# A change to a kernel

A Trainium2 kernel in Tile for eight cores. Each change is traced through the code before it is run; then its result is given, and at the end why.

## The inputs

From the reference program:

~~~python
kernel_name = 'mk_prb_d1_jaxref_r8_d83dfd'
_drawn_inputs = setup_float32
def setup_float32(seed: int=0):
    np.random.seed(seed)
    _w = jnp.asarray
    def _L0_attn_setup():
        import jax, jax.numpy as jnp
        import numpy as np
        H = 32
        G = 8
        D = 128
        HID = 512
        THETA = 10000.0
        def _rope(x, pos):
            half = D // 2
            inv_freq = 1.0 / THETA ** (jnp.arange(0, half, dtype=jnp.float32) / half)
            ang = pos[:, None].astype(jnp.float32) * inv_freq[None, :]
            cos = jnp.cos(ang)[None, None]
            sin = jnp.sin(ang)[None, None]
            x1, x2 = (x[..., :half], x[..., half:])
            return jnp.concatenate([x1 * cos - x2 * sin, x1 * sin + x2 * cos], axis=-1)
        key = jax.random.key(0)
        ks = jax.random.split(key, 9)
        s = 0.02
        return {'hidden_states': jax.random.normal(ks[0], (1, 256, HID), jnp.float32), 'Wq': jax.random.normal(ks[1], (HID, H * D), jnp.float32) * s, 'bq': jnp.zeros((H * D,), jnp.float32), 'Wk': jax.random.normal(ks[2], (HID, G * D), jnp.float32) * s, 'bk': jnp.zeros((G * D,), jnp.float32), 'Wv': jax.random.normal(ks[3], (HID, G * D), jnp.float32) * s, 'bv': jnp.zeros((G * D,), jnp.float32), 'Wo': jax.random.normal(ks[4], (H * D, HID), jnp.float32) * s, 'bo': jnp.zeros((HID,), jnp.float32)}
    _L0_attn_in = _L0_attn_setup()
    def _L0_ffn_setup():
        import jax, jax.numpy as jnp
        import numpy as np
        ALPHA = 32
        R = 16
        SCALING = ALPHA / R
        key = jax.random.key(0)
        k1, k2, k3, k4 = jax.random.split(key, 4)
        B_, S, D = (4, 256, 512)
        H, r, O = (8, R, 512)
        x = jax.random.normal(k1, (B_, S, D), dtype=jnp.float32)
        A = jax.random.normal(k2, (H, r, D), dtype=jnp.float32) * 0.02
        Bm = jax.random.normal(k3, (H, O, r), dtype=jnp.float32) * 0.02
        Wr = jax.random.normal(k4, (H, D), dtype=jnp.float32) * 0.02
        br = jnp.zeros((H,), dtype=jnp.float32)
        return {'x': x, 'A': A, 'B': Bm, 'Wr': Wr, 'br': br}
    _L0_ffn_in = _L0_ffn_setup()
    _d = {'L0_attn_hidden_states': _L0_attn_in['hidden_states'], 'L0_attn_Wq': _L0_attn_in['Wq'], 'L0_attn_bq': _L0_attn_in['bq'], 'L0_attn_Wk': _L0_attn_in['Wk'], 'L0_attn_bk': _L0_attn_in['bk'], 'L0_attn_Wv': _L0_attn_in['Wv'], 'L0_attn_bv': _L0_attn_in['bv'], 'L0_attn_Wo': _L0_attn_in['Wo'], 'L0_attn_bo': _L0_attn_in['bo'], 'L0_ffn_A': _L0_ffn_in['A'], 'L0_ffn_B': _L0_ffn_in['B'], 'L0_ffn_Wr': _L0_ffn_in['Wr'], 'L0_ffn_br': _L0_ffn_in['br']}
    _x0 = _d['L0_attn_hidden_states']
    _d['L0_attn_hidden_states'] = jax.random.normal(jax.random.fold_in(jax.random.key(0), 1), (1, 1024, 512), dtype=_x0.dtype)
    del _x0
    return _d
def setup_float32(seed=0):
    import zlib
    import numpy as np
    out = dict(_drawn_inputs(seed))
    spreads = {'L0_attn_bq': (0.0, 0.8),
     'L0_attn_bk': (0.0, 0.8),
     'L0_attn_bv': (0.0, 0.1),
     'L0_attn_bo': (0.0, 0.1),
     'L0_ffn_br': (0.0, 0.1)}
    factors = {'L0_attn_Wq': 6.127, 'L0_attn_Wk': 5.973}
    for name, (base, spread) in spreads.items():
        noise = np.random.default_rng([zlib.crc32(name.encode()), seed]).standard_normal(out[name].shape)
        drawn = base * np.exp(spread * noise) if base else spread * noise
        out[name] = jnp.asarray(drawn.astype(out[name].dtype))
    for name, factor in factors.items():
        out[name] = (out[name] * factor).astype(out[name].dtype)
    return out
def setup_inputs():
    return {k: jnp.asarray(v).astype(jnp.bfloat16) for k, v in setup_float32(0).items()}
~~~

## The kernel

This version passes the check below.

~~~python
import numpy as np
import ml_dtypes
from concourse import mybir, bass
F32 = mybir.dt.float32
BF = mybir.dt.bfloat16
ACT = mybir.ActivationFunctionType
ALU = mybir.AluOpType
AX = mybir.AxisListType
ALL = ("core_a", "core_b", "hbm")
GROUPS = [list(range(8))]
S = 1024
HID = 512
D = 128
H = 4
KT = HID // 128
NT = S // 128
CW = HID // 8
EPS = 1e-5
SAFE_LO = 1e-30
SAFE_HI = 1e30
MASKED = -3.0e38
def input_shard_spec():
    return {
        "L0_attn_Wq": (None, ALL),
        "L0_attn_bq": (ALL,),
        "L0_attn_Wk": (None, ALL),
        "L0_attn_bk": (ALL,),
        "L0_attn_Wv": (None, ALL),
        "L0_attn_bv": (ALL,),
        "L0_attn_Wo": (ALL, None),
        "L0_attn_bo": (ALL,),
        "L0_ffn_B": (None, ALL, None),
    }
def _tables():
    half = D // 2
    inv = (1.0 / 10000.0 ** (np.arange(half, dtype=np.float32) / half)).astype(np.float32)
    ang = inv[:, None] * np.arange(S, dtype=np.float32)[None, :]
    c, s = np.cos(ang), np.sin(ang)
    cos = np.concatenate([c, c], 0)
    sin = np.concatenate([s, -s], 0)
    return cos.astype(ml_dtypes.bfloat16), sin.astype(ml_dtypes.bfloat16)
def _consts():
    ident = np.eye(128, dtype=np.float32)
    return ident.astype(ml_dtypes.bfloat16)
def kernel(tc, ins, outs):
    nc = tc.nc
    x = ins["L0_attn_hidden_states"]
    out = outs[0]
    cos_np, sin_np = _tables()
    cos_d = nc.inline_tensor(cos_np, name="rope_cos")
    sin_d = nc.inline_tensor(sin_np, name="rope_sin")
    const_d = nc.inline_tensor(_consts(), name="pe_consts")
    pid = nc.sync.partition_id()
    with (
        tc.sbuf_pool(name="w", bufs=1) as wp,
        tc.sbuf_pool(name="st", bufs=2) as sp,
        tc.sbuf_pool(name="pp", bufs=24) as pp,
        tc.psum_pool(name="ps", bufs=3) as ps,
        tc.psum_pool(name="pm", bufs=3) as pm,
        tc.psum_pool(name="pc", bufs=1) as pc,
    ):
        warm = wp.tile([128, HID], BF, name="warm")
        nc.gpsimd.memset(warm[:], 0.0)
        epsc = wp.tile([128, 1], F32, name="epsc")
        nc.gpsimd.memset(epsc[:], EPS)
        wact = wp.tile([128, 1], F32, name="wact")
        nc.scalar.activation(wact[:], epsc[:], ACT.Abs_reciprocal_sqrt)
        v1 = wp.tile([128, NT, D + 1], BF, name="v1")
        nc.gpsimd.memset(v1[:, :, D:D + 1], 1.0)
        wps = ps.tile([128, HID], F32, name="wps", tag="s")
        def keep_warm(n):
            for _ in range(n):
                nc.tensor.matmul(wps[:], lhsT=warm[:, 0:128], rhs=warm[:], start=True, stop=True)
        cst = wp.tile([128, 128], BF, name="cst")
        ident = cst[:, 0:128]
        wk = wp.tile([128, KT, D], BF, name="wk")
        wv = wp.tile([128, KT, D], BF, name="wv")
        wq = wp.tile([128, KT, H * D], BF, name="wq")
        wo = wp.tile([128, H, HID], BF, name="wo")
        cos = wp.tile([128, S], BF, name="cos")
        sin = wp.tile([128, S], BF, name="sin")
        braw = wp.tile([8, D], BF, name="braw")
        xp = [wp.tile([128, 2, HID], BF, name=f"x{c}") for c in range(2)]
        xu = wp.tile([64, HID], BF, name="xu")
        xv2 = x[0].rearrange("(c t p) f -> c p t f", t=2, p=128)
        wqv = ins["L0_attn_Wq"][:, :].rearrange("(k p) n -> p k n", p=128)
        xo = wp.tile([128, NT, CW], BF, name="xo")
        a_raw = wp.tile([128, HID], BF, name="a_raw")
        wr_raw = wp.tile([8, HID], BF, name="wr_raw")
        b_raw = wp.tile([CW, 8, 16], BF, name="b_raw")
        bob = wp.tile([128, CW], BF, name="bob")
        brb = wp.tile([128, 8], BF, name="brb")
        def early_loads():
            nc.sync.dma_start(out=xp[0][:, 0], in_=xv2[0, :, 0])
            nc.scalar.dma_start(out=cst[:], in_=const_d[:, :])
            nc.sync.dma_start(out=xp[0][:, 1], in_=xv2[0, :, 1])
            nc.scalar.dma_start(out=wk[:], in_=ins["L0_attn_Wk"][:, :].rearrange("(k p) n -> p k n", p=128))
            nc.sync.dma_start(out=xp[1][:], in_=xv2[1])
            nc.sync.dma_start(out=wq[:, :, 0:256], in_=wqv[:, :, 0:256])
            nc.sync.dma_start(out=wq[:, :, 256:512], in_=wqv[:, :, 256:512])
            nc.gpsimd.dma_start(out=braw[4:5, :], in_=ins["L0_attn_bk"][:].rearrange("(h d) -> h d", d=D))
            nc.gpsimd.dma_start(out=braw[0:4, :], in_=ins["L0_attn_bq"][:].rearrange("(h d) -> h d", d=D))
            nc.gpsimd.dma_start(out=bvraw[:], in_=ins["L0_attn_bv"][:].rearrange("(h d) -> h d", d=D))
            nc.gpsimd.dma_start(out=a_raw[:], in_=ins["L0_ffn_A"][:, :, :].rearrange("h r d -> (h r) d"))
            nc.sync.dma_start(out=xu[:], in_=x[0, bass.ds(pid * 64 + 512, 64), :])
            nc.sync.dma_start(out=wv[:], in_=ins["L0_attn_Wv"][:, :].rearrange("(k p) n -> p k n", p=128))
            nc.sync.dma_start(out=cos[:], in_=cos_d[:, :])
            nc.sync.dma_start(out=sin[:], in_=sin_d[:, :])
        def late_loads():
            nc.sync.dma_start(out=wo[:], in_=ins["L0_attn_Wo"][:, :].rearrange("(h p) n -> p h n", p=128))
            nc.sync.dma_start(out=wr_raw[:], in_=ins["L0_ffn_Wr"][:, :])
            nc.sync.dma_start(out=b_raw[:], in_=ins["L0_ffn_B"][:, :, :].rearrange("h o r -> o h r"))
            nc.sync.dma_start(out=xo[:], in_=x[0].rearrange("(i p) f -> p i f", p=128)[:, :, bass.ds(pid * CW, CW)])
            nc.sync.dma_start(out=bob[:], in_=ins["L0_attn_bo"][:].partition_broadcast(128))
            nc.sync.dma_start(out=brb[:], in_=ins["L0_ffn_br"][:].partition_broadcast(128))
        bcol = wp.tile([128, 8], F32, name="bcol")
        bvcol = wp.tile([128, 1], F32, name="bvcol")
        bvraw = wp.tile([1, D], BF, name="bvraw")
        def bias_columns():
            bt = pm.tile([128, 8], BF, name="bt", tag="m")
            nc.tensor.transpose(bt[:, 0:5], braw[0:5, :], ident[0:5, 0:5])
            nc.scalar.activation(bcol[:, 0:5], bt[:, 0:5], ACT.Copy)
        def value_bias():
            bt = pm.tile([128, 8], BF, name="bt", tag="m")
            nc.tensor.transpose(bt[:, 0:1], bvraw[:], ident[0:1, 0:1])
            nc.vector.tensor_copy(bvcol[:], bt[:, 0:1])
        xns = {}
        xt = lambda t: xu[:] if t == "u" else xp[t // 2][:, t % 2, :]
        rows = lambda t: slice(0, 64) if t == "u" else slice(0, 128)
        xnTa = wp.tile([128, KT, S], BF, name="xnT")
        xnT = [xnTa[:, :, c * 256:c * 256 + 256] for c in range(4)]
        qkT = [wp.tile([128, H + 1, 256], BF, name=f"qkT{c}") for c in range(4)]
        lns = {}
        def bn(t):
            st = sp.tile([128, 6], F32, name="bst", tag="bst", bufs=5)
            nc.vector.bn_stats(st[rows(t)], xt(t))
            lns[t] = [st]
        def aggr(t):
            mv = sp.tile([128, 2], F32, name="mv", tag="mv", bufs=5)
            nc.vector.bn_aggr(mv[rows(t)], lns[t][0][rows(t)])
            rs = sp.tile([128, 1], F32, name="rs", tag="rs", bufs=5)
            nc.scalar.activation(rs[rows(t)], mv[rows(t), 1:2], ACT.Abs_reciprocal_sqrt, bias=epsc[rows(t)])
            lns[t] += [mv, rs]
        def norm(t):
            st, mv, rs = lns[t]
            xn = sp.tile([128, HID], BF, name="xn", tag="xn", bufs=5)
            nc.vector.tensor_scalar(xn[rows(t)], xt(t), mv[rows(t), 0:1], rs[rows(t)], op0=ALU.subtract, op1=ALU.mult)
            xns[t] = xn
        xuT = wp.tile([128, KT, 64], BF, name="xuT")
        def flip_upper():
            tp = pm.tile([128, KT, 64], BF, name="tu", tag="m")
            for k in range(KT):
                nc.tensor.transpose(tp[:, k, :], xns["u"][0:64, k * 128:(k + 1) * 128], ident[0:64, 0:64])
            nc.vector.tensor_copy(xuT[:], tp[:])
        def transpose_to(dst, xn, act=False, bank=None):
            if bank is None:
                tp = pm.tile([128, KT, 128], BF, name="tp", tag="m")
            else:
                tp = pc.tile([128, 2 * KT, 128], BF, name=f"tq{bank}", tag=f"c{bank}")[:, 0:KT]
            for k in range(KT):
                nc.tensor.transpose(tp[:, k, :], xn[:, k * 128:(k + 1) * 128], ident)
            if act:
                nc.scalar.activation(dst, tp[:], ACT.Copy)
            else:
                nc.vector.tensor_copy(dst, tp[:])
        def flip(t, xn, act):
            transpose_to(xnT[t // 2][:, :, (t % 2) * 128:(t % 2) * 128 + 128], xn, act, t % 2)
        groups = ((4, 0), (1, 2), (3,))
        rope_in = {}
        proj = {}
        def project_mm(c, gi, cols=slice(0, 256)):
            if c not in proj:
                proj[c] = [None] * 3, sp.tile([128, H + 1, 256], BF, name="qb", tag="qb", bufs=4)
            qs, qb = proj[c]
            if qs[gi] is None:
                if c == 3 and gi < 2:
                    qs[gi] = pc.tile([128, 2, 256], F32, name="q", tag=f"c{gi}")
                else:
                    qs[gi] = ps.tile([128, 2, 256], F32, name="q", tag="s")
            for n, u in enumerate(groups[gi]):
                w = wk if u == 4 else wq[:, :, u * D:(u + 1) * D]
                for k in range(KT):
                    nc.tensor.matmul(qs[gi][:, n, cols], lhsT=w[:, k, :], rhs=xnT[c][:, k, cols], start=k == 0, stop=k == KT - 1)
        def project_out_sb(c, gi):
            qs, qb = proj[c]
            for n, u in enumerate(groups[gi]):
                if c == 3 and gi > 0:
                    nc.vector.tensor_scalar(qb[:, u, :], qs[gi][:, n, :], bcol[:, u:u + 1], None, op0=ALU.add)
                else:
                    nc.scalar.activation(qb[:, u, :], qs[gi][:, n, :], ACT.Identity, bias=bcol[:, u:u + 1])
        def project_swap(c):
            qb = proj[c][1]
            sw = sp.tile([128, H + 1, 256], BF, name="sw", tag="sw", bufs=3)
            nc.sync.dma_start(out=sw[0:64], in_=qb[64:128])
            nc.sync.dma_start(out=sw[64:128], in_=qb[0:64])
            rope_in[c] = qb, sw
        def project(c, mid=None):
            for gi in range(3):
                project_mm(c, gi)
                project_out_sb(c, gi)
                if gi == 1 and mid:
                    mid()
            project_swap(c)
        def value_steps(c, act=False):
            vp = pm.tile([128, 2, D], F32, name="vp", tag="m")
            for a in range(2):
                for k in range(KT):
                    nc.tensor.matmul(vp[:, a], lhsT=xnT[c][:, k, a * 128:(a + 1) * 128], rhs=wv[:, k, :], start=k == 0, stop=k == KT - 1)
                if a == 0:
                    yield
            if act:
                nc.scalar.activation(v1[:, 2 * c:2 * c + 2, 0:D], vp[:], ACT.Copy)
            else:
                nc.vector.tensor_copy(v1[:, 2 * c:2 * c + 2, 0:D], vp[:])
        def value(c, act=False):
            for _ in value_steps(c, act):
                pass
        ropes = {}
        def rope_cos(c, eng):
            qb = proj[c][1]
            ra = sp.tile([128, H + 1, 256], BF, name="ra", tag="ra")
            eng.tensor_tensor(ra[:], qb[:], table(cos, c), op=ALU.mult)
            ropes[c] = ra
        rope_out = {}
        def rope_rb(c):
            rope_out[c] = sp.tile([128, H + 1, 256], BF, name="rb", tag="rb")
            nc.vector.tensor_tensor(rope_out[c][:], rope_in[c][1][:], table(sin, c), op=ALU.mult)
        def rope_add(c):
            nc.vector.tensor_tensor(qkT[c][:], ropes[c][:], rope_out[c][:], op=ALU.subtract)
        def rope_sin(c):
            rope_rb(c)
            rope_add(c)
        def table(t, c):
            return t[:, c * 256:c * 256 + 256].unsqueeze(1).to_broadcast([128, H + 1, 256])
        scale = 1.0 / float(np.sqrt(D))
        probs = {}
        rall = wp.tile([128, NT, 2, 2], F32, name="rall")
        def score(i, j):
            s = ps.tile([128, 512], F32, name="s", tag="s")
            nc.tensor.matmul(s[:], lhsT=qkT[j // 2][:, 4, (j % 2) * 128:(j % 2) * 128 + 128], rhs=qkT[i // 2][:, 0:4, (i % 2) * 128:(i % 2) * 128 + 128], start=True, stop=True)
            p = pp.tile([128, H, 128], BF, name="p", tag="p")
            nc.scalar.activation(p[:].rearrange("p h q -> p (h q)"), s[:], ACT.Exp, scale=scale)
            if j == i:
                nc.gpsimd.affine_select(out=p[:], in_=p[:], pattern=[[0, H], [1, 128]], base=0, channel_multiplier=-1, compare_op=ALU.is_ge, fill=0.0)
            probs[i, j] = p
        ctx = {}
        def pv(i, h, j):
            if h == 0 and j == 0:
                ctx[i] = [pc.tile([128, 2, 256], F32, name=f"c{b}", tag=f"c{b}")[:, :, 0:D + 1] for b in range(2)]
            if i == NT - 1 and h == 3 and j == 0:
                ctx["h3"] = ps.tile([128, 2, 256], F32, name="c3", tag="s")[:, 0, 0:D + 1]
            dst = ctx["h3"] if i == NT - 1 and h == 3 else ctx[i][h // 2][:, h % 2, :]
            nc.tensor.matmul(dst, lhsT=probs[i, j][:, h, :], rhs=v1[:, j, :], start=j == 0, stop=j == i)
        ctn = {}
        ctT = {}
        def normalise(i, b):
            c = ctx[i][b]
            r = rall[:, i, b]
            nc.vector.reciprocal(r, c[:, :, D])
            cn = sp.tile([128, 2, D], BF, name="cn", tag=f"cn{b}")
            nc.vector.tensor_tensor(cn[:], c[:, :, 0:D], r.unsqueeze(2).to_broadcast([128, 2, D]), op=ALU.mult)
            ctn[i, b] = cn
        def normalise_head(n):
            c = ctx[NT - 1][1][:, 0, :] if n == 0 else ctx["h3"]
            r = rall[:, NT - 1, 1, n:n + 1]
            nc.vector.reciprocal(r, c[:, D:D + 1])
            cn = sp.tile([128, D], BF, name="cnh", tag=f"cnh{n}")
            nc.vector.tensor_scalar(cn[:], c[:, 0:D], r, None, op0=ALU.mult)
            ctn["h", n] = cn
        def flip_head(n):
            tp = pm.tile([128, D], BF, name="ctp", tag="m")
            nc.tensor.transpose(tp[:], ctn["h", n][:], ident)
            ct = sp.tile([128, D], BF, name="cth", tag=f"cth{n}")
            nc.vector.tensor_scalar(ct[:], tp[:], bvcol[:], None, op0=ALU.add)
            ctT["h", n] = ct
        def flip_ctx(i, b):
            tp = pm.tile([128, 2, D], BF, name="ctp", tag="m")
            for n in range(2):
                nc.tensor.transpose(tp[:, n, :], ctn[i, b][:, n, :], ident)
            ct = sp.tile([128, 2, D], BF, name="ct", tag=f"ct{b}")
            nc.vector.tensor_scalar(ct[:], tp[:], bvcol[:], None, op0=ALU.add)
            ctT[i, b] = ct
        ops = {}
        def project_out(i, b):
            if b == 0:
                ops[i] = pm.tile([128, HID], F32, name="op", tag="m")
            for n in range(2):
                nc.tensor.matmul(ops[i][:], lhsT=ctT[i, b][:, n, :], rhs=wo[:, 2 * b + n, :], start=b == 0 and n == 0, stop=b == 1 and n == 1)
            if b == 1:
                part = sp.tile([128, HID], BF, name="part", tag="part", bufs=3)
                nc.scalar.activation(part[:], ops[i][:], ACT.Copy)
                send(i, part)
        xoT = wp.tile([128, KT, 128], BF, name="xoT")
        def ffn_rows():
            nc.sync.dma_start(out=xoT[:], in_=xnTa[:, :, bass.ds(pid * 128, 128)])
        xb = wp.tile([128, NT, CW], F32, name="xb")
        def ffn_a():
            nc.gpsimd.tensor_tensor(xb[:], xo[:], bob[:].unsqueeze(1).to_broadcast([128, NT, CW]), op=ALU.add)
            wt = pm.tile([128, KT, 8], BF, name="wt", tag="m")
            for k in range(KT):
                nc.tensor.transpose(wt[:, k, :], wr_raw[:, k * 128:(k + 1) * 128], ident[0:8, 0:8])
            wrT = wp.tile([128, KT, 8], BF, name="wrT")
            nc.vector.tensor_copy(wrT[:], wt[:])
            return wrT
        aT = wp.tile([128, KT, 128], BF, name="aT")
        def ffn_at():
            tp = pm.tile([128, KT, 128], BF, name="ta", tag="m")
            for k in range(KT):
                nc.tensor.transpose(tp[:, k, :], a_raw[:, k * 128:(k + 1) * 128], ident)
            return (tp,)
        def ffn_at_out(tp):
            nc.scalar.activation(aT[:], tp[:], ACT.Copy)
        def ffn_b():
            bt2 = pm.tile([128, CW], BF, name="bt2", tag="m")
            nc.tensor.transpose(bt2[:], b_raw[:].rearrange("p h r -> p (h r)"), ident[0:CW, 0:CW])
            bT = wp.tile([128, CW], BF, name="bT")
            nc.scalar.activation(bT[:], bt2[:], ACT.Copy)
            return bT
        def ffn_c(wrT):
            lo = pm.tile([128, 256], F32, name="lo", tag="m")
            for k in range(KT):
                nc.tensor.matmul(lo[:, 128:136], lhsT=xoT[:, k, :], rhs=wrT[:, k, :], start=k == 0, stop=k == KT - 1)
            for k in range(KT):
                nc.tensor.matmul(lo[:, 0:128], lhsT=xoT[:, k, :], rhs=aT[:, k, :], start=k == 0, stop=k == KT - 1)
            low = sp.tile([128, 136], F32, name="low", tag="low")
            nc.vector.tensor_copy(low[:], lo[:, 0:136])
            lg = sp.tile([128, 8], F32, name="lg", tag="lg")
            nc.vector.tensor_tensor(lg[:], low[:, 128:136], brb[:], op=ALU.add)
            mx = sp.tile([128, 1], F32, name="mx", tag="mx")
            nc.vector.tensor_reduce(mx[:], lg[:], AX.X, ALU.max, negate=True)
            ex = sp.tile([128, 8], F32, name="ex", tag="ex")
            sm = sp.tile([128, 1], F32, name="sm", tag="sm")
            nc.scalar.activation(ex[:], lg[:], ACT.Exp, bias=mx[:], accum_out=sm[:])
            return low, ex, sm
        def ffn_d(low, ex, sm):
            rc = sp.tile([128, 1], F32, name="rc", tag="rc")
            nc.vector.reciprocal(rc[:], sm[:])
            sc = sp.tile([128, 8], F32, name="sc", tag="sc")
            nc.vector.tensor_scalar(sc[:], ex[:], rc[:], 16.0, op0=ALU.mult, op1=ALU.mult)
            ls = sp.tile([128, 8, 16], BF, name="ls", tag="ls")
            nc.vector.tensor_tensor(ls[:], low[:, 0:128].rearrange("p (h r) -> p h r", h=8), sc[:].unsqueeze(2).to_broadcast([128, 8, 16]), op=ALU.mult)
            return ls
        recv = wp.tile([128, NT, 9, CW], BF, name="recv")
        spans = [(0, 3), (4, 5), (6, 6), (7, 7)]
        ow = [wp.tile([128, b - a + 1, CW], BF, name=f"o{n}") for n, (a, b) in enumerate(spans)]
        evs = [wp.tile([128, b - a + 1, 8, CW], BF, name=f"ev{n}") for n, (a, b) in enumerate(spans)]
        lsA = wp.tile([128, 8, 128], BF, name="lsA")
        votes = wp.tile([1, 8, NT * H], F32, name="votes")
        ones = wp.tile([128, 1], BF, name="ones")
        nc.gpsimd.memset(ones[:], 1.0)
        ov = out[0].rearrange("(i p) f -> p i f", p=128)
        with tc.collective(replica_groups=GROUPS, shared_outs=[recv[:, i, 0:8, :] for i in range(NT)] + [t[:] for t in evs + [lsA, votes]] + [xnTa[:, :, 512:1024]], sems=15) as cc:
            def exchange(src, dst, sem):
                inc = cc.remote_dma_broadcast_einops(dst, src, remote_sem=sem, rearrange="R p (S f) -> S p R f")
                cc.wait_inc(sem, inc, acquire=[dst])
            def send(i, part):
                exchange(part[:], recv[:, i, 0:8, :], cc.sems[i])
            def reduce(*tiles):
                for i in tiles:
                    n = next(n for n, (a, b) in enumerate(spans) if a <= i <= b)
                    with nc.allow_low_precision(reason="nine addends summed in float32, rounded once"):
                        nc.vector.tensor_reduce(ow[n][:, i - spans[n][0], :], recv[:, i].rearrange("p r f -> p f r"), AX.X, ALU.add)
            def allgather(src, dst, sem, pattern):
                inc = cc.remote_dma_broadcast_einops(dst[:], src, remote_sem=sem, repeat=pattern)
                cc.wait_inc(sem, inc, acquire=[dst[:]])
            def gather(n):
                allgather(ow[n][:], evs[n], cc.sems[9 + n], "R p i f -> S p i R f")
            def store(n):
                a, b = spans[n]
                nc.sync.dma_start(out=ov[:, a:b + 1, :], in_=evs[n][:].rearrange("p i r f -> p i (r f)"))
            def ffn_e(ls):
                lt = pm.tile([128, 128], BF, name="lt", tag="m")
                nc.tensor.transpose(lt[:], ls[:].rearrange("p h r -> p (h r)"), ident)
                lsT = wp.tile([128, 128], BF, name="lsT")
                nc.vector.tensor_copy(lsT[:], lt[:])
                allgather(lsT[:], lsA, cc.sems[8], "R p f -> S p R f")
            def ffn_f(bT):
                acc = pm.tile([128, NT, CW], F32, name="acc", tag="m")
                for i in range(NT):
                    nc.tensor.matmul(acc[:, i, :], lhsT=lsA[:, i, :], rhs=bT[:], start=True, stop=True)
                nc.vector.tensor_tensor(recv[:, :, 8, :], acc[:], xb[:], op=ALU.add)
            ffn = []
            hcol = [slice(0, 320), slice(320, 512)]
            extra = {}
            def attend(i):
                nxt = [(i + 2, i + 2)] + [(i + 2, j) for j in range(i + 2)] if i + 2 < NT else []
                pvs = [(h, j) for h in range(H) for j in range(i + 1)]
                half = len(pvs) // 2
                every = len(pvs) / max(len(nxt), 1)
                done = 0
                for n, (h, j) in enumerate(pvs):
                    while done < len(nxt) and n >= done * every:
                        score(*nxt[done])
                        done += 1
                    pv(i, h, j)
                    if n == half - 1:
                        normalise(i, 0)
                    if i < NT - 1 and n == len(pvs) - 1:
                        normalise(i, 1)
                    if i == NT - 1:
                        if n == 23:
                            normalise_head(0)
                        if n == 31:
                            normalise_head(1)
                        if n == 26:
                            flip_ctx(i, 0)
                        if n == 31:
                            flip_head(0)
                    if n == (half // 2 if i < 6 else half // 2 + 3):
                        flip_ctx(i - 1, 0)
                        flip_ctx(i - 1, 1)
                    if n == (half + half // 2 if i < NT - 1 else 23):
                        project_out(i - 1, 0)
                        project_out(i - 1, 1)
                    for f in extra.get((i, n * 8 // len(pvs)), ()) if n == 0 or n * 8 // len(pvs) != (n - 1) * 8 // len(pvs) else ():
                        f()
            with tc.manual_schedule():
                early_loads()
                keep_warm(5)
                bn(0)
                aggr(0)
                norm(0)
                bn(1)
                aggr(1)
                flip(0, xns[0], False)
                project_mm(0, 0, slice(0, 128))
                norm(1)
                flip(1, xns[1], True)
                for gi in range(1, 3):
                    project_mm(0, gi, slice(0, 128))
                bn(2)
                bn(3)
                aggr(2)
                aggr(3)
                norm(2)
                norm(3)
                bn("u")
                project_mm(0, 0, slice(128, 256))
                bias_columns()
                fa = ffn_at()
                project_out_sb(0, 0)
                flip(2, xns[2], False)
                aggr("u")
                project_mm(0, 1, slice(128, 256))
                project_out_sb(0, 1)
                flip(3, xns[3], False)
                norm("u")
                project_mm(0, 2, slice(128, 256))
                project_out_sb(0, 2)
                project_swap(0)
                value(0, True)
                ffn_at_out(*fa)
                project_mm(1, 0, slice(0, 128))
                flip_upper()
                project_mm(1, 0, slice(128, 256))
                project_out_sb(1, 0)
                allgather(xuT[:], xnTa[:, :, 512:1024].rearrange("p k (r c) -> p k r c", r=8), cc.sems[14], "R p k c -> S p k R c")
                rope_cos(0, nc.gpsimd)
                project_mm(1, 1)
                project_out_sb(1, 1)
                project_mm(1, 2)
                project_out_sb(1, 2)
                project_swap(1)
                value(1, True)
                value_bias()
                nc.scalar.activation(wact[:], epsc[:], ACT.Exp)
                late_loads()
                project_mm(2, 0)
                project_out_sb(2, 0)
                project_mm(2, 1)
                project_out_sb(2, 1)
                rope_sin(0)
                project_mm(2, 2)
                project_out_sb(2, 2)
                project_swap(2)
                rope_cos(1, nc.gpsimd)
                rope_cos(2, nc.gpsimd)
                value(2)
                rope_sin(1)
                project_mm(3, 0)
                project_out_sb(3, 0)
                score(0, 0)
                score(1, 1)
                score(1, 0)
                project_mm(3, 1)
                project_out_sb(3, 1)
                project_mm(3, 2)
                project_out_sb(3, 2)
                project_swap(3)
                ffn_rows()
                value(3)
                rope_rb(2)
                score(2, 2)
                score(2, 0)
                score(2, 1)
                for h in range(H):
                    pv(0, h, 0)
                    if h % 2:
                        normalise(0, h // 2)
                ffn.append(ffn_a())
                rope_add(2)
                extra[1, 2] = [lambda: rope_cos(3, nc.gpsimd)]
                extra[2, 2] = [lambda: ffn.append(ffn_b())]
                extra[2, 4] = [lambda: ffn.append(ffn_c(ffn[0]))]
                extra[2, 7] = [lambda: ffn.append(ffn_d(*ffn[2]))]
                extra[3, 1] = [lambda: rope_rb(3)]
                extra[3, 4] = [lambda: ffn_e(ffn[3])]
                extra[3, 6] = [lambda: rope_add(3)]
                extra[4, 5] = [lambda: ffn_f(ffn[1])]
                extra[5, 1] = [lambda: reduce(0, 1)]
                extra[5, 4] = [lambda: reduce(2, 3), lambda: gather(0), lambda: store(0)]
                extra[6, 4] = [lambda: reduce(4)]
                extra[7, 3] = [lambda: reduce(5), lambda: gather(1), lambda: store(1)]
                for i in range(1, 6):
                    attend(i)
                attend(6)
                attend(7)
                oph = [ps.tile([128, w], F32, name="oph", tag="s") for w in (320, 192)]
                cth = [ctT[7, 0][:, 0, :], ctT[7, 0][:, 1, :], ctT["h", 0][:]]
                for h in range(3):
                    if h == 2:
                        flip_head(1)
                    for n in range(2):
                        nc.tensor.matmul(oph[n][:], lhsT=cth[h], rhs=wo[:, h, hcol[n]], start=h == 0, stop=False)
                for n in range(2):
                    nc.tensor.matmul(oph[n][:], lhsT=ctT["h", 1][:], rhs=wo[:, 3, hcol[n]], start=False, stop=True)
                part7 = sp.tile([128, HID], BF, name="part7", tag="part7")
                nc.scalar.activation(part7[:, hcol[0]], oph[0][:], ACT.Copy)
                nc.vector.tensor_copy(part7[:, hcol[1]], oph[1][:])
                send(7, part7)
                reduce(6)
                inside = wp.tile([128, NT * H], F32, name="inside")
                rflat = rall[:].rearrange("p i b h -> p (i b h)")
                nc.vector.tensor_scalar(inside[:], rflat, SAFE_HI, None, op0=ALU.is_le)
                good = wp.tile([128, NT * H], BF, name="good")
                nc.vector.scalar_tensor_tensor(good[:], rflat, SAFE_LO, inside[:], op0=ALU.is_ge, op1=ALU.mult)
                total = pm.tile([1, NT * H], F32, name="total", tag="m")
                nc.tensor.matmul(total[:], lhsT=ones[:], rhs=good[:], start=True, stop=True)
                mine = wp.tile([1, NT * H], F32, name="mine")
                nc.scalar.activation(mine[:], total[:], ACT.Copy)
                allgather(mine[:], votes, cc.sems[13], "R p f -> S p R f")
                gather(2)
                reduce(7)
                gather(3)
                store(2)
                store(3)
                vsum = wp.tile([1, 1], F32, name="vsum")
                nc.vector.tensor_reduce(vsum[:], votes[:].rearrange("p r f -> p (r f)"), AX.X, ALU.add)
                bad = wp.tile([1, 1], mybir.dt.int32, name="bad")
                nc.vector.tensor_scalar(bad[:], vsum[:], 8.0 * 128 * NT * H - 0.5, None, op0=ALU.is_lt)
                flag = nc.values_load(bad[0:1, 0:1], min_val=0, max_val=1)
        with tc.If(flag != 0, preferred_fallthrough_block=False):
            partf = wp.tile([128, NT, HID], BF, name="partf")
            for i in range(NT):
                n = (i + 1) * 128
                opf = pc.tile([128, HID], F32, name="opf", tag="c1")
                for h in range(H):
                    sc = sp.tile([128, S], F32, name="sc_f", tag="sc_f")
                    for k0 in range(0, n, 256):
                        w = min(256, n - k0)
                        sf = ps.tile([128, 256], F32, name="sf", tag="s")
                        nc.tensor.matmul(sf[:, 0:w], lhsT=qkT[i // 2][:, h, (i % 2) * 128:(i % 2) * 128 + 128], rhs=qkT[k0 // 256][:, 4, 0:w], start=True, stop=True)
                        nc.scalar.activation(sc[:, k0:k0 + w], sf[:, 0:w], ACT.Copy)
                    nc.gpsimd.affine_select(out=sc[:, n - 128:n], in_=sc[:, n - 128:n], pattern=[[-1, 128]], base=0, channel_multiplier=1, compare_op=ALU.is_ge, fill=MASKED)
                    mxf = sp.tile([128, 1], F32, name="mxf", tag="mxf")
                    nc.vector.tensor_reduce(mxf[:], sc[:, 0:n], AX.X, ALU.max)
                    nc.vector.tensor_scalar(sc[:, 0:n], sc[:, 0:n], mxf[:], None, op0=ALU.subtract)
                    pf = sp.tile([128, S], BF, name="pf", tag="pf")
                    smf = sp.tile([128, 1], F32, name="smf", tag="smf")
                    nc.scalar.activation(pf[:, 0:n], sc[:, 0:n], ACT.Exp, scale=scale, accum_out=smf[:])
                    rcf = sp.tile([128, 1], F32, name="rcf", tag="rcf")
                    nc.vector.reciprocal(rcf[:], smf[:])
                    nc.vector.tensor_scalar(pf[:, 0:n], pf[:, 0:n], rcf[:], None, op0=ALU.mult)
                    cf = pc.tile([128, 128], F32, name="cf", tag="c0")
                    for j in range(i + 1):
                        tf = pm.tile([128, 128], BF, name="tf", tag="m")
                        nc.tensor.transpose(tf[:], pf[:, j * 128:j * 128 + 128], ident)
                        pt = sp.tile([128, 128], BF, name="pt", tag="pt")
                        nc.vector.tensor_copy(pt[:], tf[:])
                        nc.tensor.matmul(cf[:], lhsT=v1[:, j, 0:D], rhs=pt[:], start=j == 0, stop=j == i)
                    ctf = sp.tile([128, 128], BF, name="ctf", tag="ctf")
                    nc.vector.tensor_scalar(ctf[:], cf[:], bvcol[:], None, op0=ALU.add)
                    nc.tensor.matmul(opf[:], lhsT=ctf[:], rhs=wo[:, h, :], start=h == 0, stop=h == H - 1)
                nc.scalar.activation(partf[:, i, :], opf[:], ACT.Copy)
            recvf = wp.tile([128, NT, 8, CW], BF, name="recvf")
            evf = wp.tile([128, NT, 8, CW], BF, name="evf")
            with tc.collective(replica_groups=GROUPS, shared_outs=[recvf[:], evf[:]], sems=2) as cf2:
                inc = cf2.remote_dma_broadcast_einops(recvf[:], partf[:], remote_sem=cf2.sems[0], rearrange="R p i (S f) -> S p i R f")
                cf2.wait_inc(cf2.sems[0], inc, acquire=[recvf[:]])
                nc.vector.tensor_copy(recv[:, :, 0:8, :], recvf[:])
                of = wp.tile([128, NT, CW], BF, name="of")
                for i in range(NT):
                    with nc.allow_low_precision(reason="nine addends summed in float32, rounded once"):
                        nc.vector.tensor_reduce(of[:, i, :], recv[:, i].rearrange("p r f -> p f r"), AX.X, ALU.add)
                inc = cf2.remote_dma_broadcast_einops(evf[:], of[:], remote_sem=cf2.sems[1], repeat="R p i f -> S p i R f")
                cf2.wait_inc(cf2.sems[1], inc, acquire=[evf[:]])
                nc.sync.dma_start(out=ov[:, :, :], in_=evf[:].rearrange("p i r f -> p i (r f)"))
~~~

## The check

Each version is built for the chip and then run in the instruction-level simulator with its race detector on. The run must end, and the outputs must be finite and agree with the reference within bounds. A version can fail by a data race, a semaphore race, a deadlock, NaN or inf, wrong values, a read of memory that it has not written, or a refusal by the build. The simulator fills memory that was never written with NaN and refuses most reads of bytes that still belong to an earlier tile. Tile gives a tile its slot at its first write; tiles of one tag take their slots in the order in which the code first writes them, while other ready work may be reordered; a deadlock over slots is found when the kernel is built.

## Change 1, to the kernel above

~~~diff
--- before.py
+++ after.py
@@ -19,6 +19,7 @@
 SAFE_LO = 1e-30
 SAFE_HI = 1e30
 MASKED = -3.0e38
+LAST_BLOCK = 3
 def input_shard_spec():
     return {
         "L0_attn_Wq": (None, ALL),
@@ -55,6 +56,7 @@
         tc.sbuf_pool(name="w", bufs=1) as wp,
         tc.sbuf_pool(name="st", bufs=2) as sp,
         tc.sbuf_pool(name="pp", bufs=24) as pp,
+        tc.tile_pool(name="dp", bufs=2, space=bass.MemoryType.DRAM) as dp,
         tc.psum_pool(name="ps", bufs=3) as ps,
         tc.psum_pool(name="pm", bufs=3) as pm,
         tc.psum_pool(name="pc", bufs=1) as pc,
@@ -100,7 +102,7 @@
             nc.sync.dma_start(out=wq[:, :, 256:512], in_=wqv[:, :, 256:512])
             nc.gpsimd.dma_start(out=braw[4:5, :], in_=ins["L0_attn_bk"][:].rearrange("(h d) -> h d", d=D))
             nc.gpsimd.dma_start(out=braw[0:4, :], in_=ins["L0_attn_bq"][:].rearrange("(h d) -> h d", d=D))
-            nc.gpsimd.dma_start(out=bvraw[:], in_=ins["L0_attn_bv"][:].rearrange("(h d) -> h d", d=D))
+            nc.gpsimd.dma_start(out=bvb[:], in_=ins["L0_attn_bv"][:].partition_broadcast(128))
             nc.gpsimd.dma_start(out=a_raw[:], in_=ins["L0_ffn_A"][:, :, :].rearrange("h r d -> (h r) d"))
             nc.sync.dma_start(out=xu[:], in_=x[0, bass.ds(pid * 64 + 512, 64), :])
             nc.sync.dma_start(out=wv[:], in_=ins["L0_attn_Wv"][:, :].rearrange("(k p) n -> p k n", p=128))
@@ -114,16 +116,11 @@
             nc.sync.dma_start(out=bob[:], in_=ins["L0_attn_bo"][:].partition_broadcast(128))
             nc.sync.dma_start(out=brb[:], in_=ins["L0_ffn_br"][:].partition_broadcast(128))
         bcol = wp.tile([128, 8], F32, name="bcol")
-        bvcol = wp.tile([128, 1], F32, name="bvcol")
-        bvraw = wp.tile([1, D], BF, name="bvraw")
+        bvb = wp.tile([128, D], BF, name="bvb")
         def bias_columns():
             bt = pm.tile([128, 8], BF, name="bt", tag="m")
             nc.tensor.transpose(bt[:, 0:5], braw[0:5, :], ident[0:5, 0:5])
             nc.scalar.activation(bcol[:, 0:5], bt[:, 0:5], ACT.Copy)
-        def value_bias():
-            bt = pm.tile([128, 8], BF, name="bt", tag="m")
-            nc.tensor.transpose(bt[:, 0:1], bvraw[:], ident[0:1, 0:1])
-            nc.vector.tensor_copy(bvcol[:], bt[:, 0:1])
         xns = {}
         xt = lambda t: xu[:] if t == "u" else xp[t // 2][:, t % 2, :]
         rows = lambda t: slice(0, 64) if t == "u" else slice(0, 128)
@@ -201,19 +198,16 @@
                 if gi == 1 and mid:
                     mid()
             project_swap(c)
-        def value_steps(c, act=False):
+        def value_steps(c):
             vp = pm.tile([128, 2, D], F32, name="vp", tag="m")
             for a in range(2):
                 for k in range(KT):
                     nc.tensor.matmul(vp[:, a], lhsT=xnT[c][:, k, a * 128:(a + 1) * 128], rhs=wv[:, k, :], start=k == 0, stop=k == KT - 1)
                 if a == 0:
                     yield
-            if act:
-                nc.scalar.activation(v1[:, 2 * c:2 * c + 2, 0:D], vp[:], ACT.Copy)
-            else:
-                nc.vector.tensor_copy(v1[:, 2 * c:2 * c + 2, 0:D], vp[:])
-        def value(c, act=False):
-            for _ in value_steps(c, act):
+            nc.vector.tensor_tensor(v1[:, 2 * c:2 * c + 2, 0:D], vp[:], bvb[:].unsqueeze(1).to_broadcast([128, 2, D]), op=ALU.add)
+        def value(c):
+            for _ in value_steps(c):
                 pass
         ropes = {}
         def rope_cos(c, eng):
@@ -253,10 +247,31 @@
             nc.tensor.matmul(dst, lhsT=probs[i, j][:, h, :], rhs=v1[:, j, :], start=j == 0, stop=j == i)
         ctn = {}
         ctT = {}
+        def block_transpose(i):
+            tr = sp.tile([128, 4, 32, H], BF, name="tr", tag="tr")
+            nc.vector.transpose(tr[:].rearrange("p g c h -> p g h c"), ctn[i][:])
+            ct = sp.tile([128, 4, 32 * H], BF, name="ctb", tag="ctb", bufs=3)
+            scratch = dp.tile([4, 4, 32, 32 * H], BF, name="scratch", tag="scratch")
+            nc.sync.dma_start(out=scratch[:].rearrange("g a r f -> (a r) g f"), in_=tr[:].rearrange("p g c h -> p g (c h)"))
+            for g in range(4):
+                nc.sync.dma_start(out=ct[32 * g:32 * g + 32], in_=scratch[g].rearrange("a r f -> r a f"))
+            ctT[i] = ct[:].rearrange("p a (c h) -> p (a c) h", h=H)
         def normalise(i, b):
             c = ctx[i][b]
             r = rall[:, i, b]
             nc.vector.reciprocal(r, c[:, :, D])
+            if i <= LAST_BLOCK:
+                if b == 0:
+                    ctn[i] = sp.tile([128, 4, H, 32], BF, name="cnb", tag="cnb")
+                nc.vector.tensor_tensor(
+                    ctn[i][:, :, 2 * b:2 * b + 2, :].rearrange("p g h c -> p h g c"),
+                    c[:, :, 0:D].rearrange("p h (g c) -> p h g c", g=4),
+                    r.unsqueeze(2).unsqueeze(3).to_broadcast([128, 2, 4, 32]),
+                    op=ALU.mult,
+                )
+                if b == 1:
+                    block_transpose(i)
+                return
             cn = sp.tile([128, 2, D], BF, name="cn", tag=f"cn{b}")
             nc.vector.tensor_tensor(cn[:], c[:, :, 0:D], r.unsqueeze(2).to_broadcast([128, 2, D]), op=ALU.mult)
             ctn[i, b] = cn
@@ -271,21 +286,22 @@
             tp = pm.tile([128, D], BF, name="ctp", tag="m")
             nc.tensor.transpose(tp[:], ctn["h", n][:], ident)
             ct = sp.tile([128, D], BF, name="cth", tag=f"cth{n}")
-            nc.vector.tensor_scalar(ct[:], tp[:], bvcol[:], None, op0=ALU.add)
+            nc.vector.tensor_copy(ct[:], tp[:])
             ctT["h", n] = ct
         def flip_ctx(i, b):
             tp = pm.tile([128, 2, D], BF, name="ctp", tag="m")
             for n in range(2):
                 nc.tensor.transpose(tp[:, n, :], ctn[i, b][:, n, :], ident)
             ct = sp.tile([128, 2, D], BF, name="ct", tag=f"ct{b}")
-            nc.vector.tensor_scalar(ct[:], tp[:], bvcol[:], None, op0=ALU.add)
+            nc.vector.tensor_copy(ct[:], tp[:])
             ctT[i, b] = ct
         ops = {}
         def project_out(i, b):
             if b == 0:
                 ops[i] = pm.tile([128, HID], F32, name="op", tag="m")
             for n in range(2):
-                nc.tensor.matmul(ops[i][:], lhsT=ctT[i, b][:, n, :], rhs=wo[:, 2 * b + n, :], start=b == 0 and n == 0, stop=b == 1 and n == 1)
+                lhsT = ctT[i][:, :, 2 * b + n] if i <= LAST_BLOCK else ctT[i, b][:, n, :]
+                nc.tensor.matmul(ops[i][:], lhsT=lhsT, rhs=wo[:, 2 * b + n, :], start=b == 0 and n == 0, stop=b == 1 and n == 1)
             if b == 1:
                 part = sp.tile([128, HID], BF, name="part", tag="part", bufs=3)
                 nc.scalar.activation(part[:], ops[i][:], ACT.Copy)
@@ -386,7 +402,7 @@
                 nxt = [(i + 2, i + 2)] + [(i + 2, j) for j in range(i + 2)] if i + 2 < NT else []
                 pvs = [(h, j) for h in range(H) for j in range(i + 1)]
                 half = len(pvs) // 2
-                every = len(pvs) / max(len(nxt), 1)
+                every = len(pvs) / max(len(nxt), 1) if i > 1 else 1
                 done = 0
                 for n, (h, j) in enumerate(pvs):
                     while done < len(nxt) and n >= done * every:
@@ -406,12 +422,16 @@
                             flip_ctx(i, 0)
                         if n == 31:
                             flip_head(0)
-                    if n == (half // 2 if i < 6 else half // 2 + 3):
-                        flip_ctx(i - 1, 0)
-                        flip_ctx(i - 1, 1)
-                    if n == (half + half // 2 if i < NT - 1 else 23):
-                        project_out(i - 1, 0)
-                        project_out(i - 1, 1)
+                    if i - 1 > LAST_BLOCK:
+                        if n == half // 2 + 3:
+                            flip_ctx(i - 1, 0)
+                            flip_ctx(i - 1, 1)
+                        if n == (half + half // 2 if i < NT - 1 else 23):
+                            project_out(i - 1, 0)
+                            project_out(i - 1, 1)
+                    if 0 <= i - 2 <= LAST_BLOCK and n == (half + half // 2 if i < 5 else half + 2):
+                        project_out(i - 2, 0)
+                        project_out(i - 2, 1)
                     for f in extra.get((i, n * 8 // len(pvs)), ()) if n == 0 or n * 8 // len(pvs) != (n - 1) * 8 // len(pvs) else ():
                         f()
             with tc.manual_schedule():
@@ -448,7 +468,7 @@
                 project_mm(0, 2, slice(128, 256))
                 project_out_sb(0, 2)
                 project_swap(0)
-                value(0, True)
+                value(0)
                 ffn_at_out(*fa)
                 project_mm(1, 0, slice(0, 128))
                 flip_upper()
@@ -461,8 +481,7 @@
                 project_mm(1, 2)
                 project_out_sb(1, 2)
                 project_swap(1)
-                value(1, True)
-                value_bias()
+                value(1)
                 nc.scalar.activation(wact[:], epsc[:], ACT.Exp)
                 late_loads()
                 project_mm(2, 0)
@@ -508,8 +527,9 @@
                 extra[3, 6] = [lambda: rope_add(3)]
                 extra[4, 5] = [lambda: ffn_f(ffn[1])]
                 extra[5, 1] = [lambda: reduce(0, 1)]
-                extra[5, 4] = [lambda: reduce(2, 3), lambda: gather(0), lambda: store(0)]
-                extra[6, 4] = [lambda: reduce(4)]
+                extra[5, 4] = [lambda: reduce(2)]
+                extra[6, 1] = [lambda: reduce(3), lambda: gather(0), lambda: store(0)]
+                extra[6, 6] = [lambda: reduce(4)]
                 extra[7, 3] = [lambda: reduce(5), lambda: gather(1), lambda: store(1)]
                 for i in range(1, 6):
                     attend(i)
@@ -579,7 +599,7 @@
                         nc.vector.tensor_copy(pt[:], tf[:])
                         nc.tensor.matmul(cf[:], lhsT=v1[:, j, 0:D], rhs=pt[:], start=j == 0, stop=j == i)
                     ctf = sp.tile([128, 128], BF, name="ctf", tag="ctf")
-                    nc.vector.tensor_scalar(ctf[:], cf[:], bvcol[:], None, op0=ALU.add)
+                    nc.vector.tensor_copy(ctf[:], cf[:])
                     nc.tensor.matmul(opf[:], lhsT=ctf[:], rhs=wo[:, h, :], start=h == 0, stop=h == H - 1)
                 nc.scalar.activation(partf[:, i, :], opf[:], ACT.Copy)
             recvf = wp.tile([128, NT, 8, CW], BF, name="recvf")
~~~

### Trace

1. The diff in order.
- `LAST_BLOCK = 3`, and pool `dp`: DRAM, 2 bufs.
- `bvraw` [1,128] and `bvcol` go. `bvb` [128,128] BF is loaded by a broadcast on gpsimd. `value_bias` and its pm "m" tile go.
- `value_steps`: the evacuation becomes a VectorE add of `vp` (PSUM) and `bvb`.
- `block_transpose`: tags tr (2 bufs), ctb (3), scratch (2, DRAM); one VectorE transpose and five sync DMAs.
- `normalise` for i<=3 writes tag cnb (2 bufs) and then block-transposes.
- `flip_head`, `flip_ctx` and the fallback `ctf` become plain copies.
- `project_out` picks a strided `lhsT` for i<=3.
- `attend`: `every` is 1 for i=1, and project_out(0..3) move two blocks later.
- `extra`: reduce and gather 0 move.

2. Is any old name still read? `bvcol` was read in `flip_head`, `flip_ctx` and `ctf`, and all three lines are replaced. `value_bias()` and the `True` arguments of `value` are gone. `bvb` is bound after `early_loads` is defined but before it is called. Its writer is the gpsimd DMA in `early_loads`, ahead of `value(0)`. The sharded bv holds 1024/8 = 128 values, which fits [128, D].

3. Is the bias still counted once? v1 columns 0..127 become V+bv, and column 128 stays 1.0. Then sum(p(V+bv))/sum(p) = ctx + bv, and the later adds are gone. In the fallback, `pf` is multiplied by `rcf` before the matmul with `v1[:, j, 0:D]`, so its weights sum to about 1 and `cf` already holds bv. The add has one PSUM input and one SBUF input; the Trainium skill forbids only a second tensor input from PSUM. This holds up to a bf16 rounding.

4. Does the removed "m" tile or the engine change upset the pm slots? The order is bt, ta, vp(0), tu, vp(1). With 3 slots, tu takes bt's slot, read out in `bias_columns`. vp(1) takes ta's, whose reader `ffn_at_out` is written before it. No tile waits for a later instruction.

5. The new multiply in `normalise`. Output view: h step 32, g step 128, c step 1, shape [128,2,4,32]. Input `c[:, :, 0:D]` splits 128 into g=4, c=32 (steps 256, 32, 1). The scalar view is [128,2,4,32] with steps 1, 0, 0. The Trainium skill's DVE operand page gives this instruction three 3-D patterns, and its SBUF page counts partitions separately, so three free dims fit. b=0 writes heads 0,1 and b=1 heads 2,3, so all of cnb is written before the transpose. `rall[:, i, b]` is still filled for the vote.

6. The data path, by index. cnb[q,g,h,c] = ctx[q,h,32g+c]. A 32x32 block transpose inside partition group a gives view [32a+r, g, h, c] = cnb[32a+c, g, h, r]. `"p g c h -> p g h c"` stores that at tr[32a+r, g, c, h] = ctx[32a+c, h, 32g+r].
The scratch write `"g a r f -> (a r) g f"` has steps a=4096, r=128, which merge over 32 rows. So scratch[g,a,r,4c+h] receives that value. The read for each g gives ct[32g+r, a, 4c+h].
The final view merges a (step 128) with c (step 4, 32 of them). Thus ctT[d, q, h] = ctx[q,h,d] with d=32g+r, q=32a+c. For q=37, d=70, h=2: a=1, c=5, g=2, r=6; stored at ct[70, 1, 22] and read at (32+5, 2). This is right.

7. Are the transpose operands legal? Both are BF in SBUF, 128 partitions by 512 elements, each a multiple of 32, and the input is contiguous. The output has three free dims with innermost step 4 elements. The Trainium skill gives 32x32 blocks, SBUF to SBUF; it does not say whether a stepped output is allowed. A builder check there remains open.

8. The DMAs. The write is [128,4,128] against [128,4,128]; the reads are [32,4,128] against `ct[32*g:32*g+32]`. On the SBUF side only dim 0 steps partitions. The scratch is written by one sync DMA and read by four on the same queue. The skill's DMA page says two DMAs on one queue are not ordered. Is a wait present? `scratch` is a pool tile, so Tile records the read-after-write and places a completion wait, as it does for ct before the matmul. The four reads cover partitions 0..127, so ct has no unwritten bytes.

9. Slots. ctb: i=0 is written before attend(1), i=1 at the end of attend(1). project_out(0) runs in attend(2) at n=9, before block 2 is made at n=11. Block 3 takes slot 0 at the end of attend(3), after that reader. project_out(1) is at n=12 of attend(3), project_out(2) at n=15 of attend(4), project_out(3) at n=14 of attend(5). At most three are live. tr(2) waits only on earlier DMAs. cnb is freed by the transpose.

10. Can the sync queue close a cycle? `ffn_rows` precedes block_transpose(0) and waits for the remote gather issued earlier. The transpose DMAs then wait on VectorE, which waits on pv(0). No wait there needs a later sync instruction.

11. `attend` bookkeeping. i=1: score(3,·) runs at n=0..3 and needs only qkT[0] and qkT[1], both added already. Live p tiles are 2+3+4 = 9 of 24. i=5: project_out(3) at n=14, flip(4) at n=15, project_out(4) at n=18. i=6: flip(5) at 17, project_out(5) at 21. i=7: flip(6) at 19, project_out(6) at 23, flip_ctx(7,0) at 26. Every block is projected once.

12. Sends against reductions. reduce(0,1) at attend(5) n=3 follows send(1). reduce(2) at n=12 follows send(2) in attend(4). reduce(3) at attend(6) n=4 follows send(3) in attend(5). gather(0) follows all four rows of `ow[0]`. reduce(4) at n=21 follows send(4), and reduce(5) at attend(7) n=12 follows send(5). Semaphore indices and increments are unchanged.

13. `lhsT=ctT[i][:, :, 2*b+n]` is [128,128] with column step 4, starting on a 2-byte boundary. The Trainium skill admits column steps to 1024 even for fast weight load. Accumulation into `ops[i]` keeps one start and one stop. SBUF grows by roughly 7 KiB; the printed tiles sum to near 186 KiB of 208. PSUM stays at eight banks.

14. Weighing. No wrong index, missing writer or cyclic wait was found. The riskiest new access is the strided transpose through DRAM; the index in step 6 and Tile's dependency on `scratch` close it. The residue is a builder refusal of the stepped transpose output, or its handling of a DRAM tile here. The forecast is a pass.

Verdict before the run: it passes the check (chance of passing: 80 in 100).

### Result

The version passed the check.

## Why change 1 passed

A near version read memory that it had not written, or went out of bounds:

~~~text
concourse.bass_interp.WorkerFailure: Worker process crashed during simulation: 2 (exit code 1), 7 (exit code 1), 8 (exit code 1)
Worker 2 raised RuntimeError: Attempt to read data for sbuf tensor recv_154 (id: 39) accessed memory that's partially uninitialized
(The other workers' errors are in this exception's `raised`, and on stderr.)
~~~

From that version to this one:

~~~diff
--- before.py
+++ after.py
@@ -430,5 +430,5 @@
                             project_out(i - 1, 0)
                             project_out(i - 1, 1)
-                    if 0 <= i - 2 <= LAST_BLOCK and n == len(pvs) - 2:
+                    if 0 <= i - 2 <= LAST_BLOCK and n == (half + half // 2 if i < 5 else half + 2):
                         project_out(i - 2, 0)
                         project_out(i - 2, 1)
@@ -529,5 +529,5 @@
                 extra[5, 1] = [lambda: reduce(0, 1)]
                 extra[5, 4] = [lambda: reduce(2)]
-                extra[5, 7] = [lambda: reduce(3), lambda: gather(0), lambda: store(0)]
+                extra[6, 1] = [lambda: reduce(3), lambda: gather(0), lambda: store(0)]
                 extra[6, 6] = [lambda: reduce(4)]
                 extra[7, 3] = [lambda: reduce(5), lambda: gather(1), lambda: store(1)]
~~~

The tightest new order is each row's `send(i, part)` against the `reduce` that reads `recv[:, i]`. `cc.wait_inc` executes nothing by default; this core's reads and writes of the acquired buffer wait for the count only if they are traced after it, so a `reduce` traced before the `send` of its row has no wait for the peers' data.

In the near version attend(5) has 24 `pvs`. `extra[5, 7]` fires at n=21 (21*8//24 = 7), while `n == len(pvs) - 2` places `project_out(3)`, and so `send(3, part)`, at n=22. `reduce(3)` thus came one trip early and read slots 0:8 of row 3 before any peer's data was awaited. "partially uninitialized" on `recv_154` fits: `ffn_f` had written slot 8. The message names no row, but by the printed order row 3 alone is reduced before its `send`; rows 0 to 2 were sent by attend(4) n=18.

The passing version puts `project_out(3)` at `half + 2` = 14 of attend(5), and `reduce(3)` at n=4 of attend(6). By the order in the code either move alone would put the send first (not run). `reduce(4)` at n=21 of attend(6) follows `send(4)` at n=18 of attend(5).

On a chip. No chip run of this version is shown, and a pass in the simulator leaves that open.

The trace in hindsight. The forecast was right. Step 12 decided it: it set every moved `reduce` behind its `send`, and its numbers recount correctly. Step 11 is false in three places: "flip(4) at n=15" is n=9 (half 12, 6+3), "flip(5) at 17" is n=10 (half 14, 7+3), and "flip(6) at 19" is n=11 (half 16, 8+3). Each flip still precedes its projection at 18, 21 and 23. Step 1's "move two blocks later" is also wrong: each of project_out(0..3) moves one block later, from attend(i + 1) to attend(i + 2). Step 14 ranked the DRAM transpose as riskiest; the near run shows the send-before-reduce order was at least as fragile. The open doubts of step 7 and step 14, the stepped transpose output and the DRAM tile, are settled for the build and simulator only. Step 13's total near 186 KiB recounts to about 185 without padding.

To carry over. When a projection that ends in a remote send and the reduction of its row are both moved inside an unrolled loop, compute the trip number of each and check that the send with its `wait_inc` is traced first, since a read traced earlier gets no wait.
